# Attention output projection and normalisation rewritten channel-major: per-half steps with weights stationary, a per-partition bias and a transpose back, plus respaced steps and DMA queues

A Trainium2 kernel in Tile, reviewed for correctness before it was run.

## The reference

~~~python
import numpy as np
import jax
import jax.numpy as jnp
def _softmax(x, axis=-1):
    return jax.nn.softmax(x, axis=axis)
def _gelu(x):
    return jax.nn.gelu(x, approximate=True)
def _silu(x):
    return jax.nn.silu(x)
def _sigmoid(x):
    return jax.nn.sigmoid(x)
def _layernorm(x, axis=-1, eps=1e-05):
    m = jnp.mean(x, axis=axis, keepdims=True)
    v = jnp.var(x, axis=axis, keepdims=True)
    return (x - m) / jnp.sqrt(v + eps)
def _scatter_add(tgt, idx, src, axis=0):
    return tgt.at[idx].add(src)
def _segment_sum(src, seg, n):
    return jax.ops.segment_sum(src, seg, n)
kernel_name = 'mk_prb_d1_jaxref_r8_3d8673'
def setup_inputs(seed: int=0):
    np.random.seed(seed)
    _w = jnp.asarray
    def _L0_attn_setup():
        import jax, jax.numpy as jnp
        import numpy as np
        from jax import lax
        SPLIT = 8
        DIM = 16
        EPS = 1e-05
        def _branch(q, k, v, cw, cb, H_sp, W_sp, Hg, Wg):
            B, N, C = q.shape
            hd = C
            scale = hd ** (-0.5)
            wsz = H_sp * W_sp
            nh, nw = (Hg // H_sp, Wg // W_sp)
            def part(t):
                t = t.reshape(B, nh, H_sp, nw, W_sp, C).transpose(0, 1, 3, 2, 4, 5)
                return t.reshape(-1, wsz, 1, hd).transpose(0, 2, 1, 3)
            vimg = v.reshape(B, nh, H_sp, nw, W_sp, C).transpose(0, 1, 3, 5, 2, 4)
            vimg = vimg.reshape(-1, C, H_sp, W_sp)
            lepe = lax.conv_general_dilated(vimg, cw, (1, 1), [(1, 1), (1, 1)], dimension_numbers=('NCHW', 'OIHW', 'NCHW'), feature_group_count=C)
            lepe = lepe + cb[None, :, None, None]
            lepe = lepe.reshape(-1, 1, hd, wsz).transpose(0, 1, 3, 2)
            vw = vimg.reshape(-1, 1, hd, wsz).transpose(0, 1, 3, 2)
            attn = jax.nn.softmax(part(q) * scale @ jnp.swapaxes(part(k), -1, -2), axis=-1)
            out = attn @ vw + lepe
            out = out.transpose(0, 2, 1, 3).reshape(B, nh, nw, H_sp, W_sp, C)
            out = out.transpose(0, 1, 3, 2, 4, 5).reshape(B, N, C)
            return out
        key = jax.random.key(seed)
        ks = jax.random.split(key, 8)
        B, H, W = (8, 256, 256)
        d = DIM
        h = d // 2
        return {'x': jax.random.normal(ks[0], (B, H, W), jnp.float32), 'qkv_w': jax.random.normal(ks[1], (d, 3 * d), jnp.float32) * d ** (-0.5), 'conv_w0': jax.random.normal(ks[2], (h, 1, 3, 3), jnp.float32) * 0.3, 'conv_b0': jax.random.normal(ks[3], (h,), jnp.float32) * 0.02, 'conv_w1': jax.random.normal(ks[4], (h, 1, 3, 3), jnp.float32) * 0.3, 'conv_b1': jax.random.normal(ks[5], (h,), jnp.float32) * 0.02, 'proj_w': jax.random.normal(ks[6], (d, d), jnp.float32) * d ** (-0.5), 'proj_b': jax.random.normal(ks[7], (d,), jnp.float32) * 0.02, 'ln_w': jnp.ones((d,), jnp.float32), 'ln_b': jnp.zeros((d,), jnp.float32)}
    _L0_attn_in = _L0_attn_setup()
    def _L0_ffn_setup():
        import jax, jax.numpy as jnp
        import numpy as np
        H = 256
        I = 176
        E = 16
        G = 4
        TOPK_GROUP = 2
        TOP_K = 6
        N_SHARED = 2
        SCALE_FACTOR = 2.5
        B, S = (2, 256)
        def _gate(hs_flat, gate_weight, bias):
            T = hs_flat.shape[0]
            logits = hs_flat @ gate_weight.T
            scores = jax.nn.sigmoid(logits)
            scores_for_choice = scores + bias[None, :]
            gs = scores_for_choice.reshape(T, G, E // G)
            group_scores = jnp.sum(jax.lax.top_k(gs, 2)[0], axis=-1)
            _, group_idx = jax.lax.top_k(group_scores, TOPK_GROUP)
            group_mask = jnp.zeros((T, G), scores.dtype).at[jnp.arange(T)[:, None], group_idx].set(1.0)
            score_mask = jnp.repeat(group_mask, E // G, axis=1)
            tmp_scores = jnp.where(score_mask > 0, scores_for_choice, 0.0)
            _, topk_idx = jax.lax.top_k(tmp_scores, TOP_K)
            topk_weight = jnp.take_along_axis(scores, topk_idx, axis=1)
            topk_weight = topk_weight / (jnp.sum(topk_weight, axis=-1, keepdims=True) + 1e-20)
            topk_weight = topk_weight * SCALE_FACTOR
            return (topk_idx, topk_weight)
        key = jax.random.key(seed)
        ks = jax.random.split(key, 8)
        scale = 0.01
        SI = I * N_SHARED
        return {'hidden_states': jax.random.normal(ks[0], (B, S, H), jnp.float32), 'gate_weight': jax.random.uniform(ks[1], (E, H), jnp.float32, -0.05, 0.05), 'e_score_correction_bias': jnp.zeros((E,), jnp.float32), 'gate_proj': jax.random.normal(ks[2], (E, I, H), jnp.float32) * scale, 'up_proj': jax.random.normal(ks[3], (E, I, H), jnp.float32) * scale, 'down_proj': jax.random.normal(ks[4], (E, H, I), jnp.float32) * scale, 'shared_gate_w': jax.random.normal(ks[5], (SI, H), jnp.float32) * scale, 'shared_up_w': jax.random.normal(ks[6], (SI, H), jnp.float32) * scale, 'shared_down_w': jax.random.normal(ks[7], (H, SI), jnp.float32) * scale}
    _L0_ffn_in = _L0_ffn_setup()
    _d = {'L0_attn_x': _L0_attn_in['x'], 'L0_attn_qkv_w': _L0_attn_in['qkv_w'], 'L0_attn_conv_w0': _L0_attn_in['conv_w0'], 'L0_attn_conv_b0': _L0_attn_in['conv_b0'], 'L0_attn_conv_w1': _L0_attn_in['conv_w1'], 'L0_attn_conv_b1': _L0_attn_in['conv_b1'], 'L0_attn_proj_w': _L0_attn_in['proj_w'], 'L0_attn_proj_b': _L0_attn_in['proj_b'], 'L0_attn_ln_w': _L0_attn_in['ln_w'], 'L0_attn_ln_b': _L0_attn_in['ln_b'], 'L0_ffn_gate_weight': _L0_ffn_in['gate_weight'], 'L0_ffn_e_score_correction_bias': _L0_ffn_in['e_score_correction_bias'], 'L0_ffn_gate_proj': _L0_ffn_in['gate_proj'], 'L0_ffn_up_proj': _L0_ffn_in['up_proj'], 'L0_ffn_down_proj': _L0_ffn_in['down_proj'], 'L0_ffn_shared_gate_w': _L0_ffn_in['shared_gate_w'], 'L0_ffn_shared_up_w': _L0_ffn_in['shared_up_w'], 'L0_ffn_shared_down_w': _L0_ffn_in['shared_down_w']}
    _x0 = _d['L0_attn_x']
    _d['L0_attn_x'] = jax.random.normal(jax.random.fold_in(jax.random.key(seed), 1), (2, 1024, 256), dtype=_x0.dtype)
    del _x0
    return _d
def reference(L0_attn_x, L0_attn_qkv_w, L0_attn_conv_w0, L0_attn_conv_b0, L0_attn_conv_w1, L0_attn_conv_b1, L0_attn_proj_w, L0_attn_proj_b, L0_attn_ln_w, L0_attn_ln_b, L0_ffn_gate_weight, L0_ffn_e_score_correction_bias, L0_ffn_gate_proj, L0_ffn_up_proj, L0_ffn_down_proj, L0_ffn_shared_gate_w, L0_ffn_shared_up_w, L0_ffn_shared_down_w):
    def _L0_attn_ref(x, qkv_w, conv_w0, conv_b0, conv_w1, conv_b1, proj_w, proj_b, ln_w, ln_b):
        import jax, jax.numpy as jnp
        import numpy as np
        from jax import lax
        SPLIT = 8
        DIM = 16
        EPS = 1e-05
        def _branch(q, k, v, cw, cb, H_sp, W_sp, Hg, Wg):
            B, N, C = q.shape
            hd = C
            scale = hd ** (-0.5)
            wsz = H_sp * W_sp
            nh, nw = (Hg // H_sp, Wg // W_sp)
            def part(t):
                t = t.reshape(B, nh, H_sp, nw, W_sp, C).transpose(0, 1, 3, 2, 4, 5)
                return t.reshape(-1, wsz, 1, hd).transpose(0, 2, 1, 3)
            vimg = v.reshape(B, nh, H_sp, nw, W_sp, C).transpose(0, 1, 3, 5, 2, 4)
            vimg = vimg.reshape(-1, C, H_sp, W_sp)
            lepe = lax.conv_general_dilated(vimg, cw, (1, 1), [(1, 1), (1, 1)], dimension_numbers=('NCHW', 'OIHW', 'NCHW'), feature_group_count=C)
            lepe = lepe + cb[None, :, None, None]
            lepe = lepe.reshape(-1, 1, hd, wsz).transpose(0, 1, 3, 2)
            vw = vimg.reshape(-1, 1, hd, wsz).transpose(0, 1, 3, 2)
            attn = jax.nn.softmax(part(q) * scale @ jnp.swapaxes(part(k), -1, -2), axis=-1)
            out = attn @ vw + lepe
            out = out.transpose(0, 2, 1, 3).reshape(B, nh, nw, H_sp, W_sp, C)
            out = out.transpose(0, 1, 3, 2, 4, 5).reshape(B, N, C)
            return out
        B, H, W = x.shape
        Hg, Wg = (H // 4, W // 4)
        C = DIM
        tok = x.reshape(B, H * W // C, C)
        qkv = (tok @ qkv_w).reshape(B, -1, 3, C)
        q, k, v = (qkv[:, :, 0], qkv[:, :, 1], qkv[:, :, 2])
        h = C // 2
        x1 = _branch(q[..., :h], k[..., :h], v[..., :h], conv_w0, conv_b0, 1, SPLIT, Hg, Wg)
        x2 = _branch(q[..., h:], k[..., h:], v[..., h:], conv_w1, conv_b1, SPLIT, 1, Hg, Wg)
        att = jnp.concatenate([x1, x2], axis=-1) @ proj_w + proj_b
        mu = att.mean(-1, keepdims=True)
        var = ((att - mu) ** 2).mean(-1, keepdims=True)
        normed = (att - mu) * lax.rsqrt(var + EPS) * ln_w + ln_b
        tok = tok + normed
        return jnp.transpose(tok, (0, 2, 1)).reshape(B, H, W)
    def _L0_ffn_ref(hidden_states, gate_weight, e_score_correction_bias, gate_proj, up_proj, down_proj, shared_gate_w, shared_up_w, shared_down_w):
        import jax, jax.numpy as jnp
        import numpy as np
        H = 256
        I = 176
        E = 16
        G = 4
        TOPK_GROUP = 2
        TOP_K = 6
        N_SHARED = 2
        SCALE_FACTOR = 2.5
        B, S = (2, 256)
        def _gate(hs_flat, gate_weight, bias):
            T = hs_flat.shape[0]
            logits = hs_flat @ gate_weight.T
            scores = jax.nn.sigmoid(logits)
            scores_for_choice = scores + bias[None, :]
            gs = scores_for_choice.reshape(T, G, E // G)
            group_scores = jnp.sum(jax.lax.top_k(gs, 2)[0], axis=-1)
            _, group_idx = jax.lax.top_k(group_scores, TOPK_GROUP)
            group_mask = jnp.zeros((T, G), scores.dtype).at[jnp.arange(T)[:, None], group_idx].set(1.0)
            score_mask = jnp.repeat(group_mask, E // G, axis=1)
            tmp_scores = jnp.where(score_mask > 0, scores_for_choice, 0.0)
            _, topk_idx = jax.lax.top_k(tmp_scores, TOP_K)
            topk_weight = jnp.take_along_axis(scores, topk_idx, axis=1)
            topk_weight = topk_weight / (jnp.sum(topk_weight, axis=-1, keepdims=True) + 1e-20)
            topk_weight = topk_weight * SCALE_FACTOR
            return (topk_idx, topk_weight)
        b, s, h = hidden_states.shape
        hs = hidden_states.reshape(-1, h)
        T = hs.shape[0]
        topk_idx, topk_weight = _gate(hs, gate_weight, e_score_correction_bias)
        comb = jnp.zeros((T, E), hs.dtype).at[jnp.arange(T)[:, None], topk_idx].add(topk_weight)
        out = jnp.zeros_like(hs)
        for e in range(E):
            g = hs @ gate_proj[e].T
            u = hs @ up_proj[e].T
            inter = jax.nn.silu(g) * u
            out = out + comb[:, e:e + 1] * (inter @ down_proj[e].T)
        y = out.reshape(b, s, h)
        sg = hidden_states @ shared_gate_w.T
        su = hidden_states @ shared_up_w.T
        shared_out = jax.nn.silu(sg) * su @ shared_down_w.T
        return y + shared_out
    x = L0_attn_x
    xn = _layernorm(x, axis=-1)
    x = x + _L0_attn_ref(xn, L0_attn_qkv_w, L0_attn_conv_w0, L0_attn_conv_b0, L0_attn_conv_w1, L0_attn_conv_b1, L0_attn_proj_w, L0_attn_proj_b, L0_attn_ln_w, L0_attn_ln_b) + _L0_ffn_ref(xn, L0_ffn_gate_weight, L0_ffn_e_score_correction_bias, L0_ffn_gate_proj, L0_ffn_up_proj, L0_ffn_down_proj, L0_ffn_shared_gate_w, L0_ffn_shared_up_w, L0_ffn_shared_down_w)
    return x
_drawn_inputs = setup_inputs
def setup_inputs(seed=0):
    import zlib
    import numpy as np
    out = dict(_drawn_inputs(seed))
    spreads = {'L0_attn_ln_w': (1.0, 0.2),
     'L0_attn_ln_b': (0.0, 0.1),
     'L0_ffn_e_score_correction_bias': (0.0, 0.8)}
    factors = {'L0_attn_conv_b1': 3.861,
     'L0_attn_proj_b': 2.912,
     'L0_ffn_gate_weight': 8.0,
     'L0_ffn_gate_proj': 8.0,
     'L0_ffn_up_proj': 8.0,
     'L0_ffn_down_proj': 8.0,
     'L0_ffn_shared_gate_w': 8.0,
     'L0_ffn_shared_up_w': 8.0,
     'L0_ffn_shared_down_w': 8.0,
     'L0_attn_conv_b0': 3.847}
    for name, (base, spread) in spreads.items():
        noise = np.random.default_rng([zlib.crc32(name.encode()), seed]).standard_normal(out[name].shape)
        drawn = base * np.exp(spread * noise) if base else spread * noise
        out[name] = jnp.asarray(drawn.astype(out[name].dtype))
    for name, factor in factors.items():
        out[name] = (out[name] * factor).astype(out[name].dtype)
    return out
~~~

## The kernel before

This version passed the check below.

Parts that the change does not touch are left out, as marked.

~~~python
from contextlib import ExitStack
import concourse.bass as bass
import concourse.tile as tile
from concourse import mybir
from concourse._compat import with_exitstack
from concourse.masks import make_identity
F32 = mybir.dt.float32
F16 = mybir.dt.float16
BF16 = mybir.dt.bfloat16
I32 = mybir.dt.int32
AF = mybir.ActivationFunctionType
ALU = mybir.AluOpType
AX = mybir.AxisListType
PE = mybir.EngineType.PE
DVE = mybir.EngineType.DVE
ACT = mybir.EngineType.Activation
PSUM = bass.MemoryType.PSUM
DRAM = bass.MemoryType.DRAM
P = 128
B, H, W = 2, 1024, 256
C = 16
HD = 8
WIN = 8
NW = 4
E, I = 16, 176
HI = I // 2
NG, PER = 4, 4
TOPG, TOPK = 2, 6
SCALE = 2.5
EPS = 1e-5
UNITS = E * I
NCH = 25
ROUTED = UNITS // P
NBLK = 4
TB = 512
ROWS = B * H
NTL = ROWS // P
ROW = W + E
NX = 32
EARLY = 4
KEYBITS = 13
@with_exitstack
def csw_block_moe(ctx: ExitStack, tc: tile.TileContext, x, qkv_w, conv_w0, conv_b0, conv_w1, conv_b1,
                  proj_w, proj_b, ln_w, ln_b, gate_w, e_bias, w1, w2, out):
    nc = tc.nc
    const = ctx.enter_context(tc.tile_pool(name="const", bufs=1))
    big = ctx.enter_context(tc.tile_pool(name="big", bufs=1))
    work = ctx.enter_context(tc.tile_pool(name="work", bufs=1))
    small = ctx.enter_context(tc.tile_pool(name="small", bufs=2))
    route = ctx.enter_context(tc.tile_pool(name="route", bufs=1))
    dram = ctx.enter_context(tc.tile_pool(name="dram", bufs=1, space=DRAM))
    ps_u = ctx.enter_context(tc.tile_pool(name="ps_u", bufs=3, space=PSUM))
    ps_t = ctx.enter_context(tc.tile_pool(name="ps_t", bufs=1, space=PSUM))
    ps_m = ctx.enter_context(tc.tile_pool(name="ps_m", bufs=2, space=PSUM))
    def by_hl(t):
        return t.rearrange("(p l) d -> p l d", l=16)
    x_rows = x.rearrange("b r d -> (b r) d")
    xx = big.tile([P, 16, ROW], F32, name="xx", tag="xx")
    for g in range(4):
        (nc.sync if g % 2 == 0 else nc.scalar).dma_start(out=xx[:, 4 * g : 4 * g + 4, 0:W],
                                                         in_=by_hl(x_rows)[:, 4 * g : 4 * g + 4, :])
    ident = const.tile([P, P], F32, name="ident")
    make_identity(nc, ident)
    eps = const.tile([P, 1], F32, name="eps")
    nc.vector.memset(eps, EPS)
    gw = const.tile([P, 2, E], F32, name="gw")
    nc.sync.dma_start(out=gw, in_=gate_w.rearrange("(h p) e -> p h e", p=P))
    def spread(name, v):
        t = const.tile([P, v.shape[0]], F32, name=name)
        nc.gpsimd.dma_start(out=t, in_=v.partition_broadcast(P))
        return t
    ebias = spread("ebias", e_bias)
    def counted(name, pattern, mult, dtypes, base=0):
        n = pattern[-1][1]
        ints = small.tile([P, n], I32, name=name + "_i", tag=f"ints{n}")
        nc.gpsimd.iota(ints, pattern=pattern, base=base, channel_multiplier=mult)
        out_ = []
        for d in dtypes:
            t = const.tile([P, n], d, name=f"{name}_{len(out_)}")
            nc.vector.tensor_copy(t, ints)
            out_.append(t)
        return out_
    (row_h,) = counted("row", [[1, P]], 0, [F16])
    row_f, row_i = counted("srow", [[1, 16]], 0, [F32, F16])
    (part_no,) = counted("part", [[0, 1]], 1, [F32])
    one_f = const.tile([P, 1], F32, name="one_f")
    nc.vector.memset(one_f, 1.0)
    row_no, row_noh = counted("nat", [[1, 16]], 16, [F32, F16])
    ones = const.tile([P, P], BF16, name="ones")
    nc.vector.memset(ones, 1.0)
    again = const.tile([P, 16, 16], F32, name="again")
    nc.vector.memset(again, 1.0)
    nc.vector.memset(again[:, :, 0:1], 0.0)
    top = const.tile([P, E], I32, name="top")
    nc.vector.memset(top, 1 << (KEYBITS - 1))
    w1s = big.tile([P, 2, 2, UNITS], F32, name="w1s")
    w2s = big.tile([HI, 2, E, W], F32, name="w2s")
    room = big.tile([P, 4096], F32, name="room", tag="oT")
    NS = NCH - ROUTED
    w1h = room[:, 0 : 4 * NS * P].rearrange("p (a h n) -> p a h n", a=2, h=2)
    w2h = room[:, 4 * NS * P : 4 * NS * P + NS * W].rearrange("p (m d) -> p m d", m=NS)
    hmr = room[:, 4 * NS * P + NS * W : 4 * NS * P + NS * W + 3 * TB].rearrange("p (m n) -> p m n", m=3)
    lower = room[:, 4096 - E * E :].rearrange("p (e f) -> p e f", e=E)
    nc.gpsimd.memset(lower, 1.0)
# ... lines 105 to 110 left out
    for m in range(NS):
        nc.sync.dma_start(out=w1h[:, :, :, P * m : P * m + P], in_=w1[ROUTED + m])
        nc.sync.dma_start(out=w2h[:, m], in_=w2[ROUTED + m])
    for m in range(ROUTED):
        nc.sync.dma_start(out=w1s[:, :, :, P * m : P * m + P], in_=w1[m])
    for s in range(2):
        for q in range(4):
            nc.sync.dma_start(out=w2s[:, s, 4 * q : 4 * q + 4, :],
                              in_=w2_flat[0:UNITS].rearrange("(e s p) d -> s p e d", s=2, p=HI)[s, :, 4 * q : 4 * q + 4])
    lw = spread("lw", ln_w)
    lb = spread("lb", ln_b)
    pb = spread("pb", proj_b)
    qpT = const.tile([4 * C, C], F32, name="qpT")
    nc.gpsimd.dma_start(out=qpT[0 : 3 * C, :], in_=qkv_w.rearrange("i k -> k i"))
    nc.gpsimd.dma_start(out=qpT[3 * C : 4 * C, :], in_=proj_w.rearrange("i k -> k i"))
    wvT = const.tile([C, C], F32, name="wvT")
    nc.gpsimd.dma_start(out=wvT, in_=qkv_w.rearrange("i k -> k i")[2 * C : 3 * C, :])
    tp = const.tile([C, 5], F32, name="tp")
# ... lines 129 to 133 left out
    cbc = const.tile([C, 1], F32, name="cbc")
    nc.gpsimd.dma_start(out=cbc[0:HD, :], in_=conv_b0.unsqueeze(1))
    nc.gpsimd.dma_start(out=cbc[HD:C, :], in_=conv_b1.unsqueeze(1))
    band = const.tile([P, 3, 8], F32, name="band")
    nc.gpsimd.memset(band, 1.0)
    for d, shift in enumerate((0, 1, -1)):
        nc.gpsimd.affine_select(out=band[:, d, :], in_=band[:, d, :], pattern=[[-C, 8]], compare_op=ALU.is_ge,
                                fill=0.0, base=C * shift, channel_multiplier=1)
        nc.gpsimd.affine_select(out=band[:, d, :], in_=band[:, d, :], pattern=[[C, 8]], compare_op=ALU.is_ge,
                                fill=0.0, base=C - 1 - C * shift, channel_multiplier=-1)
    xw_d = dram.tile([ROWS, ROW], F32, name="xw_d")
    pre_d = dram.tile([ROWS, W], F32, name="pre_d")
    xnT = big.tile([P, 2, 16, P], F32, name="xnT")
    for g in range(4):
        rows = [xx[:, 4 * g + l, 0:W] for l in range(4)]
        st = small.tile([P, 4, 6], F32, name="st")
        mv = small.tile([P, 4, 2], F32, name="mv")
# ... lines 151 to 154 left out
        rs = small.tile([P, 4], F32, name="rs")
        nc.scalar.activation(rs, mv[:, :, 1], AF.Sqrt, bias=eps)
        nc.vector.reciprocal(rs, rs)
        for l in range(4):
            nc.vector.tensor_scalar(rows[l], rows[l], mv[:, l, 0:1], rs[:, l : l + 1], op0=ALU.subtract, op1=ALU.mult)
        for h in range(2):
            pt = ps_m.tile([P, 4, P], F32, tag="m", name="pt")
            for l in range(4):
                nc.tensor.transpose(pt[:, l, :], rows[l][:, P * h : P * h + P], ident)
            to = xnT[:, h, 4 * g : 4 * g + 4, :]
            if h == 0:
                nc.scalar.copy(to, pt)
            else:
                nc.vector.tensor_copy(to, pt)
    pl = ps_m.tile([P, 16, E], F32, tag="m", name="pl")
    for c in range(16):
        for h in range(2):
            nc.tensor.matmul(pl[:, c, :], lhsT=xnT[:, h, c, :], rhs=gw[:, h, :], start=(h == 0), stop=(h == 1))
    def shared_steps():
        ysh = big.tile([P, 16, W], F32, name="ysh", tag="ysum")
        hms = {}
        def up(k, m):
            if m == 0:
                nc.scalar.dma_start(out=ysh[:, 4 * k : 4 * k + 4, :], in_=by_hl(x_rows)[:, 4 * k : 4 * k + 4, :])
            pg = ps_u.tile([P, TB], F32, tag="u", name="pg")
            pu = ps_u.tile([P, TB], F32, tag="u", name="pu") if m % 2 else ps_t.tile([P, TB], F32, tag="y1", name="pu")
            for half, ps in ((0, pg), (1, pu)):
                for h in range(2):
                    nc.tensor.matmul(ps, lhsT=w1h[:, half, h, P * m : P * m + P],
                                     rhs=xnT[:, h, 4 * k : 4 * k + 4, :].rearrange("p l q -> p (l q)"), start=(h == 0),
                                     stop=(h == 1))
            hm = hmr[:, m]
# ... lines 187 to 189 left out
        def down(k, c):
            py = ps_t.tile([P, W], F32, tag=("y0", "h")[c % 2], name="py", padded_shape=[P, TB])
            for m in range(3):
                nc.tensor.matmul(py, lhsT=hms[k, m][:, P * c : P * c + P], rhs=w2h[:, m], start=(m == 0), stop=(m == 2))
            to = ysh[:, 4 * k + c, :]
            nc.vector.tensor_tensor(to, to, py, ALU.add)
            if c == 3:
                nc.sync.dma_start(out=by_hl(pre_d)[:, 4 * k : 4 * k + 4, :], in_=ysh[:, 4 * k : 4 * k + 4, :])
        for k in range(NBLK):
            for m in range(NS):
                up(k, m)
                yield
            for c in range(4):
                down(k, c)
                yield
    share = shared_steps()
    def meanwhile(n=1):
# ... lines 207 to 209 left out
    tmp = work.tile([P, 8, 16, E], F32, tag="qk", name="tmp")
    sc, ch, above, level, nth, wt, t6, t7 = (tmp[:, n] for n in range(8))
    nc.scalar.activation(sc, pl, AF.Sigmoid)
    nc.vector.tensor_tensor(ch, sc, ebias.unsqueeze(1).to_broadcast(full), ALU.add)
# ... lines 214 to 229 left out
    gt = work.tile(gfull, F32, tag="v", name="gt")
    eq = work.tile(gfull, F32, tag="xo", name="eq")
# ... lines 232 to 242 left out
    top8 = route.tile([P, 16, 8], F32, name="top8")
# ... lines 244 to 246 left out
    need = route.tile([P, 16], F32, name="need")
    nc.vector.tensor_tensor(above, ch, sixth, ALU.is_gt)
    nc.vector.tensor_tensor(level, ch, sixth, ALU.is_equal)
    nc.vector.tensor_reduce(out=need, in_=above, axis=AX.X, op=ALU.add)
    nc.vector.tensor_scalar(need, need, -1.0, float(TOPK), op0=ALU.mult, op1=ALU.add)
    def scan(to, of):
        flat = [t.rearrange("p a b -> p (a b)") for t in (to, again, of)]
        nc.vector.tensor_tensor_scan(flat[0], flat[1], flat[2], 0.0, op0=ALU.mult, op1=ALU.add)
    meanwhile(1)
    scan(nth, level)
    nc.vector.tensor_tensor(nth, nth, need.unsqueeze(2).to_broadcast(full), ALU.is_le)
    nc.vector.tensor_tensor(nth, nth, level, ALU.mult)
    sel = above
    nc.vector.tensor_tensor(sel, sel, nth, ALU.add)
    meanwhile(1)
    ws = route.tile([P, 16], F32, name="ws")
# ... lines 263 to 268 left out
    for g in range(4):
        nc.sync.dma_start(out=by_hl(xw_d)[:, 4 * g : 4 * g + 4, :], in_=xx[:, 4 * g : 4 * g + 4, :])
    meanwhile(1)
    nsel = route.tile([P, E], F32, name="nsel")
    nselb = route.tile([P, E], BF16, name="nselb")
    nc.vector.tensor_reduce(out=nsel, in_=sel.rearrange("p c e -> p e c"), axis=AX.X, op=ALU.add)
    nc.vector.tensor_copy(nselb, nsel)
    pn_ = ps_m.tile([P, E], F32, tag="m", name="pn_")
    nc.tensor.matmul(pn_, lhsT=ones, rhs=nselb, start=True, stop=True)
    count = route.tile([P, E], F32, name="count")
    nc.vector.tensor_copy(count, pn_)
# ... lines 280 to 285 left out
    rank = route.tile([P, E], F32, name="rank")
    ranki = route.tile([P, 2, E], I32, name="ranki")
    bit = route.tile([P, E], F32, name="bit")
# ... lines 289 to 292 left out
    key = route.tile([P, 16], F32, name="key")
# ... lines 294 to 296 left out
    kb = work.tile([P, 16, P], F32, tag="prod", name="kb")
    for q in range(4):
        pk = ps_m.tile([P, 4, P], F32, tag="m", name="pk")
        for l in range(4):
            c = 4 * q + l
            nc.tensor.transpose(pk[:, l, :], key[:, c : c + 1].to_broadcast([P, P]), ident)
        nc.scalar.copy(kb[:, 4 * q : 4 * q + 4, :], pk)
    meanwhile(2)
    kbf = kb.rearrange("p c q -> p (c q)")
    pos = route.tile([P, 16], F32, name="pos")
    for c in range(16):
        if c % 5 in (1, 3):
            junk = work.tile([P, ROWS], BF16, tag="xo", name="junk")
            nc.scalar.activation(junk, kbf, AF.Sign, bias=key[:, c : c + 1], scale=-1.0, accum_out=pos[:, c : c + 1])
            nc.vector.tensor_scalar(pos[:, c : c + 1], pos[:, c : c + 1], float(ROWS - 1), 0.5, op0=ALU.add, op1=ALU.mult)
        else:
            junk = work.tile([P, ROWS], BF16, tag="v", name="junk")
# ... lines 314 to 316 left out
    cut = route.tile([P, 3, 16], I32, name="cut")
    place = route.tile([P, 2, 16], F16, name="place")
# ... lines 319 to 322 left out
    ohp = work.tile([P, 16, P], F16, tag="v", name="ohp")
    oht = work.tile([P, 2, 16, NTL], F16, tag="prod", name="oht")
    selh = route.tile([P, 16, E], F16, name="selh")
    nc.vector.tensor_copy(selh, sel)
    wide, flat = [P, 16, P], [P, 16, NTL]
    nc.vector.tensor_tensor(oht[:, 0], row_i.unsqueeze(1).to_broadcast(flat), place[:, 0].unsqueeze(2).to_broadcast(flat),
                            ALU.is_equal)
    nc.vector.tensor_tensor(ohp, row_h.unsqueeze(1).to_broadcast(wide), place[:, 1].unsqueeze(2).to_broadcast(wide),
                            ALU.is_equal)
    nc.vector.tensor_tensor(oht[:, 1], oht[:, 0], row_noh.unsqueeze(2).to_broadcast(flat), ALU.mult)
    pof = ps_m.tile([P, NTL], F32, tag="m", name="pof")
    for c in range(16):
        nc.tensor.matmul(pof, lhsT=ohp[:, c, :], rhs=oht[:, 1, c, :], start=(c == 0), stop=(c == 15))
    phas = ps_m.tile([NTL, E], F32, tag="m", name="phas")
    for c in range(16):
        nc.tensor.matmul(phas, lhsT=oht[:, 0, c, :], rhs=selh[:, c, :], start=(c == 0), stop=(c == 15))
    of = route.tile([P, NTL], I32, name="of")
    nc.vector.tensor_copy(of, pof)
    diag = route.tile([NTL, NTL, E], BF16, name="diag")
    has = route.tile([NTL, E], F32, name="has")
    nc.vector.tensor_scalar(has, phas, 0.0, None, op0=ALU.is_gt)
    nc.vector.tensor_tensor(diag, has.unsqueeze(1).to_broadcast([NTL, NTL, E]),
                            ident[0:NTL, 0:NTL].unsqueeze(2).to_broadcast([NTL, NTL, E]), ALU.mult)
    pf = ps_m.tile([P, NTL, E], F32, tag="m", name="pf")
    nc.tensor.matmul(pf.rearrange("p t e -> p (t e)"), lhsT=ones[0:NTL, :], rhs=diag.rearrange("p t e -> p (t e)"),
                     start=True, stop=True)
    fl, nth2, more = level, nth, wt
    nc.vector.tensor_copy(fl, pf)
# ... lines 351 to 353 left out
    first = work.tile(six, F32, tag="prod", name="first")
    nc.vector.tensor_tensor(first, nth2.unsqueeze(2).to_broadcast(six),
                            row_f[:, 1 : TOPK + 1].unsqueeze(1).unsqueeze(3).to_broadcast(six), ALU.is_equal)
    firstb = work.tile(six, BF16, tag="xo", name="firstb")
    nc.vector.tensor_copy(firstb, first)
    nc.vector.tensor_tensor(first, first, row_f.unsqueeze(1).unsqueeze(2).to_broadcast(six), ALU.mult)
    e6f = route.tile([P, NTL, TOPK], F32, name="e6f")
    nc.vector.tensor_reduce(out=e6f.rearrange("p t k -> p (t k)"), in_=first.rearrange("p t k e -> p (t k) e"), axis=AX.X,
                            op=ALU.add)
    e6 = route.tile([1, NTL * TOPK], I32, name="e6")
    nc.vector.tensor_copy(e6, e6f[0:1].rearrange("p t k -> p (t k)"))
    pair_i = work.tile([P, NTL, E], I32, tag="sg", name="pair_i", bufs=2)
# ... lines 366 to 368 left out
    nc.vector.tensor_scalar(more, nth2, float(TOPK), None, op0=ALU.is_gt)
    upto = above
    nc.vector.tensor_tensor_scan(upto.rearrange("p t e -> p (t e)"), one_f.to_broadcast([P, NTL * E]),
                                 more.rearrange("p t e -> p (t e)"), 0.0, op0=ALU.mult, op1=ALU.add)
    xnum = route.tile([P, 4], F32, name="xnum")
    left = route.tile([1, 1], I32, name="left")
# ... lines 375 to 378 left out
    px = ps_m.tile([1, 2, P], F32, tag="m", name="px")
    for q in range(2):
# ... lines 381 to 384 left out
        nc.vector.tensor_reduce(out=xnum[:, q : q + 1], in_=more.rearrange("p t e -> p (t e)"), axis=AX.X, op=ALU.add)
        nc.tensor.matmul(px[:, q, :], lhsT=xnum[:, q : q + 1], rhs=ident, start=True, stop=True)
    NXM = NTL * (E - TOPK)
    xrow = route.tile([1, 3, NXM], I32, name="xrow")
# ... lines 389 to 395 left out
    def weights_prepared():
        qp8 = work.tile([4 * C, 8, C], F32, tag="sg", name="qp8", bufs=2)
        nc.vector.tensor_copy(qp8, qpT.unsqueeze(1).to_broadcast([4 * C, 8, C]))
        pqp = ps_m.tile([P, 4 * C], F32, tag="m", name="pqp")
        nc.tensor.transpose(pqp, qp8.rearrange("k t c -> k (t c)"), ident[0 : 4 * C, 0 : 4 * C])
        qprep = const.tile([P, 4 * C], F32, name="qprep")
        nc.vector.tensor_copy(qprep, pqp)
        qrep, prep = qprep[:, 0 : 3 * C], qprep[:, 3 * C : 4 * C]
        wq = const.tile([P, 3, 8, C], F32, name="wq")
        for s in range(3):
            nc.vector.tensor_tensor(wq[:, s], qrep[:, C * s : C * s + C].unsqueeze(1).to_broadcast([P, 8, C]),
                                    band[:, 0, :].unsqueeze(2).to_broadcast([P, 8, C]), ALU.mult)
        def centred(v):
            m = small.tile([P, 1], F32, tag="cm", name="cm")
            nc.vector.tensor_reduce(out=m, in_=v, axis=AX.X, op=ALU.add)
            nc.vector.tensor_scalar(m, m, 1.0 / C, None, op0=ALU.mult)
            nc.vector.tensor_scalar(v, v, m, None, op0=ALU.subtract)
        centred(prep)
        centred(pb)
        wp = const.tile([P, 8, C], F32, name="wp")
        nc.vector.tensor_tensor(wp, prep.unsqueeze(1).to_broadcast([P, 8, C]),
                                band[:, 0, :].unsqueeze(2).to_broadcast([P, 8, C]), ALU.mult)
        rd = const.tile([C, 5, C], F32, name="rd")
        nc.vector.tensor_tensor(rd, prep[0:C, :].unsqueeze(1).to_broadcast([C, 5, C]),
                                tp.unsqueeze(2).to_broadcast([C, 5, C]), ALU.mult)
        wvr = work.tile([C, 2, 8, C], F32, tag="xd", name="wvr", bufs=2)
        nc.vector.tensor_copy(wvr[:, 0], wvT.unsqueeze(1).to_broadcast([C, 8, C]))
        nc.vector.tensor_copy(wvr[:, 1].rearrange("p t c -> p (t c)"), cbc.to_broadcast([C, P]))
        pm = ps_m.tile([P, 6, C], F32, tag="m", name="pm")
        nc.tensor.matmul(pm[:, 0:5, :].rearrange("p d c -> p (d c)"), lhsT=wvr[:, 0].rearrange("p t c -> p (t c)"),
                         rhs=rd.rearrange("p d c -> p (d c)"), start=True, stop=True)
        nc.tensor.matmul(pm[:, 5, :], lhsT=wvr[:, 1].rearrange("p t c -> p (t c)"), rhs=prep[0:C, :], start=True,
                         stop=True)
        nc.vector.tensor_tensor(pb, pb, pm[:, 5, :], ALU.add)
        mm = const.tile([P, 5, C], F32, name="mm")
        nc.vector.tensor_copy(mm, pm[:, 0:5, :])
        lp = const.tile([P, 3, 8, C], F32, name="lp")
        part = work.tile([P, 2, 8, C], F32, tag="xo", name="part")
        def banded(to, tap, d):
            nc.vector.tensor_tensor(to, mm[:, tap, :].unsqueeze(1).to_broadcast([P, 8, C]),
                                    band[:, d, :].unsqueeze(2).to_broadcast([P, 8, C]), ALU.mult)
        banded(lp[:, 0], 1, 0)
        banded(part[:, 0], 0, 1)
        banded(part[:, 1], 2, 2)
        banded(lp[:, 1], 3, 0)
        banded(lp[:, 2], 4, 0)
        nc.vector.tensor_tensor(lp[:, 0], lp[:, 0], part[:, 0], ALU.add)
        nc.vector.tensor_tensor(lp[:, 0], lp[:, 0], part[:, 1], ALU.add)
        return wq, wp, lp
    wq, wp, lp = weights_prepared()
    oT = big.tile([P, 4, 2, 4, P], F32, name="oT", tag="oT")
    def attention(b, h):
        steps = []
        qk = work.tile([P, 2, 2, 8, WIN, HD], F32, tag="qk", name=f"qk{b}{h}")
        v = work.tile([P, 2, 8, HD, WIN], F32, tag="v", name=f"v{b}{h}")
        s = work.tile([P, 16, WIN, WIN], F32, tag="f1024", name=f"s{b}{h}", bufs=3)
        o = work.tile([P, 16, WIN, HD], F32, tag="f1024", name=f"o{b}{h}", bufs=3)
        xo = work.tile([P, 8, 8, C], F32, tag="xo", name=f"xo{b}{h}")
        sums = small.tile([P, 16, WIN], F32, name=f"sums{b}{h}", tag="sums")
        rows = work.tile([P, 8, P], F32, tag="f1024", name=f"rows{b}{h}", bufs=3)
        full = [P, NW, WIN, WIN, HD]
        def gather():
            for i in range(2):
                nc.scalar.copy(rows[:, 4 * i : 4 * i + 4].rearrange("p i (w r) -> p i w r", r=4),
                               xnT[:, h, :, 64 * b : 64 * b + 64].rearrange("p (i r) (w u) -> p u i w r", r=4, u=2)[:, i])
        def project(i):
            pq = ps_m.tile([P, 3, 8, C], F32, tag="m", name="pq")
            nc.tensor.matmul(pq.rearrange("p s t c -> p (s t c)"), lhsT=rows[:, i],
                             rhs=wq.rearrange("p s t c -> p (s t c)"), start=True, stop=True)
            nc.scalar.copy(qk[:, :, 0, i], pq[:, 0:2, :, 0:HD])
            nc.scalar.copy(qk[:, :, 1, :, i], pq[:, 0:2, :, HD:C])
            nc.scalar.copy(v[:, 0, i], pq[:, 2, :, 0:HD].rearrange("p t c -> p c t"))
            nc.scalar.copy(v[:, 1, :, :, i], pq[:, 2, :, HD:C])
        def scores(n):
            pr = work.tile([P, NW, WIN, WIN, HD], F32, tag="prod", name="pr")
# ... lines 471 to 474 left out
        def softmax():
            top = small.tile([P, P], F32, tag="top", name="top")
# ... lines 477 to 482 left out
        def values(n):
            pr = work.tile([P, NW, WIN, HD, WIN], F32, tag="prod", name="pv")
# ... lines 485 to 488 left out
        def divide():
            for br in range(2):
                to = xo[:, :, :, HD * br : HD * br + HD]
                if br:
                    to = to.rearrange("p i t c -> p t i c")
                nc.vector.tensor_tensor(to, o[:, 8 * br : 8 * br + 8],
                                        sums[:, 8 * br : 8 * br + 8, :].unsqueeze(3).to_broadcast([P, 8, WIN, HD]),
                                        ALU.mult)
        def transposed(i):
            po = ps_m.tile([P, 4, P], F32, tag="m", name="po")
            for j in range(4):
                nc.tensor.transpose(po[:, j, :], xo[:, i + j].rearrange("p t c -> p (t c)"), ident)
            to = oT.rearrange("p g h r (b w i) -> p g h b i w r", b=B, i=2)[:, :, h, b, i // 4]
            nc.scalar.copy(to, po.rearrange("p j (w r) -> p j w r", r=4))
        steps.append(gather)
        for i in range(8):
            steps.append(lambda i=i: project(i))
        for n in range(0, 16, NW):
            steps.append(lambda n=n: scores(n))
        steps.append(softmax)
        for n in range(0, 16, NW):
            steps.append(lambda n=n: values(n))
        steps.append(divide)
        for i in (0, 4):
            steps.append(lambda i=i: transposed(i))
        return steps
    def edges():
        xe = [work.tile([P, 4, 2, P], F32, tag=tag, name="xe") for tag in ("v", "xo")]
        for t in xe:
            nc.gpsimd.memset(t, 0.0)
        pairs = xnT.rearrange("p h l (q e) -> p l h q e", e=2)
        for h in range(2):
            above, below = (t[:, :, h].rearrange("p l (q e) -> p l q e", e=2) for t in xe)
            nc.vector.tensor_copy(above[:, :, :, 1], pairs[:, 12:16, h, :, 0])
            nc.vector.tensor_copy(below[:, :, :, 0], pairs[:, 0:4, h, :, 1])
        return xe
    def attended(g, xe, att):
        a = work.tile([P, 64, C], F32, tag="f1024", name="a", bufs=3)
        sq = work.tile([P, 64, C], F32, tag="f1024", name="sq", bufs=3)
        xr = work.tile([P, 4, W], F32, tag="f1024", name="xr", bufs=3)
        nc.sync.dma_start(out=xr, in_=by_hl(xw_d)[:, 4 * g : 4 * g + 4, 0:W])
        wide = [P, 64, C]
        for u in range(2):
            pp = ps_m.tile([P, 2, 2, P], F32, tag="m", name="pp")
            for l in range(2):
                hl = 4 * g + 2 * u + l
                for h in range(2):
                    terms = [(xnT[:, h, hl, :], lp[:, 0]),
                             (xnT[:, h, hl - 4, :] if hl >= 4 else xe[0][:, hl, h], lp[:, 1]),
                             (xnT[:, h, hl + 4, :] if hl < 12 else xe[1][:, hl - 12, h], lp[:, 2])]
                    terms.append((oT[:, g, h, 2 * u + l], wp))
                    for n, (l_, r_) in enumerate(terms):
                        nc.tensor.matmul(pp[:, l, h, :], lhsT=l_, rhs=r_.rearrange("p t c -> p (t c)"), start=(n == 0),
                                         stop=(n == len(terms) - 1))
            nc.vector.tensor_tensor(a[:, 32 * u : 32 * u + 32], pp.rearrange("p l h (t c) -> p (l h t) c", c=C),
                                    pb.unsqueeze(1).to_broadcast([P, 32, C]), ALU.add)
        nc.scalar.activation(sq, a, AF.Square)
        var = small.tile([P, 64], F32, tag="var", name="var")
        nc.vector.tensor_reduce(out=var, in_=sq, axis=AX.X, op=ALU.add)
        nc.scalar.activation(var, var, AF.Sqrt, bias=eps, scale=1.0 / C)
        nc.vector.reciprocal(var, var)
        nc.vector.tensor_tensor(a, a, var.unsqueeze(2).to_broadcast(wide), ALU.mult)
        nc.vector.tensor_tensor(a, a, lw.unsqueeze(1).to_broadcast(wide), ALU.mult)
        nc.vector.tensor_tensor(a, a, lb.unsqueeze(1).to_broadcast(wide), ALU.add)
        for m in range(2):
            cols = [t[:, :, 8 * m : 8 * m + 8].rearrange("p n c -> p c n")
                    for t in (a, xr.rearrange("p l (t c) -> p (l t) c", c=C))]
            nc.vector.tensor_tensor(att[m][:, :, 64 * g : 64 * g + 64], cols[0], cols[1], ALU.add)
    xsT = big.tile([P, NTL, 2, P], F32, name="xsT", tag="xx")
    ysum = big.tile([P, NTL, W], F32, name="ysum", tag="ysum")
    nc.gpsimd.memset(ysum[:, EARLY:NTL, :], 0.0)
    wsrt = route.tile([P, 1 + NTL * E], F32, name="wsrt")
    nc.vector.memset(wsrt[:, 0:1], 0.0)
    w6 = route.tile([P, NTL * TOPK], F32, name="w6")
    st_ = {}
    def sorted_tile(t):
        xg = work.tile([P, ROW], F32, tag="xg", name="xg", bufs=3)
        nc.gpsimd.indirect_dma_start(out=xg, out_offset=None, in_=xw_d[:, :],
                                     in_offset=bass.IndirectOffsetOnAxis(ap=of[:, t : t + 1], axis=0))
        px_ = ps_m.tile([P, 2, P], F32, tag="m", name="px_")
        for h in range(2):
            nc.tensor.transpose(px_[:, h, :], xg[:, P * h : P * h + P], ident)
        nc.scalar.copy(xsT[:, t], px_)
        w = wsrt[:, 1 + E * t : 1 + E * t + E]
        nc.vector.tensor_copy(w, xg[:, W:ROW])
        wf = small.tile([P, TOPK, E], F32, tag="wf", name="wf")
        nc.vector.tensor_tensor(wf, firstb[:, t], w.unsqueeze(1).to_broadcast([P, TOPK, E]), ALU.mult)
        nc.vector.tensor_reduce(out=w6[:, TOPK * t : TOPK * t + TOPK], in_=wf, axis=AX.X, op=ALU.add)
    def number(ap, engine, top_):
        return nc.values_load(ap, engines=[engine], min_val=0, max_val=top_,
                              skip_runtime_bounds_check_because="made from a count below it")
    def up(s, lhs, e, w):
        pu = ps_u.tile([P, 2, I], F32, tag="u", name="pr_u")
        for h in range(2):
            nc.tensor.matmul(pu, lhsT=lhs[:, h, :], rhs=w1s[:, :, h, bass.ds(e * I, I)], start=(h == 0), stop=(h == 1))
        sg = work.tile([P, I], F32, tag="sg", name="sg", bufs=2, padded_shape=[P, P + P])
        nc.scalar.activation(sg, pu[:, 0, :], AF.Silu)
        hm = work.tile([P, I], F32, tag="hm", name="hm", bufs=3)
        nc.vector.scalar_tensor_tensor(hm, sg, w, pu[:, 1, :], op0=ALU.mult, op1=ALU.mult)
        return hm
    def hidden(hm):
        ph = ps_t.tile([HI, 2, P], F32, tag="h", name="ph", padded_shape=[HI, 4, P])
        for s in range(2):
            nc.tensor.transpose(ph[:, s, :], hm[:, HI * s : HI * s + HI], ident)
        hT = work.tile([HI, 2, P], F32, tag="hT", name="hT", bufs=2)
        nc.scalar.copy(hT, ph)
        return hT
    def down(py, hT, e, start, stop):
        for s in range(2):
            nc.tensor.matmul(py, lhsT=hT[:, s, :], rhs=w2s[:, s].rearrange("p e d -> p (e d)")[:, bass.ds(e * W, W)],
                             start=start and s == 0, stop=stop and s == 1)
    def sum_tile(n):
        return ps_t.tile([P, W], F32, tag=f"y{n % 2}", name="pr_y", padded_shape=[P, TB])
    def picked(of_, t, name):
        to = work.tile([P, 2, P], F32, tag="xd", name=name, bufs=2)
        nc.scalar.copy(to.rearrange("p h q -> p (h q)"), of_.rearrange("p t h q -> p (t h q)")[:, bass.ds(t * W, W)])
        return to
    sums = {}
    def slots():
        def six_of(t):
            for k in range(TOPK):
                n = TOPK * t + k
                yield ("six", t, k), xsT[:, t], (lambda n=n: number(e6[0:1, n : n + 1], PE, E - 1)), w6[:, n : n + 1]
        for t in range(EARLY):
            yield from six_of(t)
        for n in range(NX):
            lhs = picked(xsT, number(xrow[0:1, 1, n : n + 1], ACT, NTL - 1), "xd")
            pair = number(xrow[0:1, 0, n : n + 1], DVE, NTL * E)
            yield ("extra", n, 0), lhs, (lambda n=n: number(xrow[0:1, 2, n : n + 1], PE, E - 1)), wsrt[:, bass.ds(pair, 1)]
        for t in range(EARLY, NTL):
            yield from six_of(t)
    def finished(what, hT, e):
        kind, n, k = what
        if kind == "six":
# ... lines 623 to 625 left out
            if k == TOPK - 1:
                py = sums.pop(n)
                if n < EARLY:
                    nc.scalar.copy(ysum[:, n, :], py)
                else:
                    nc.vector.tensor_tensor(ysum[:, n, :], ysum[:, n, :], py, ALU.add)
                done_tiles.append(n)
        else:
            py = sum_tile(n)
            down(py, hT, e, True, True)
            t = number(xrow[0:1, 1, n : n + 1], DVE, NTL - 1)
            to = ysum.rearrange("p t d -> p (t d)")[:, bass.ds(t * W, W)]
            nc.vector.tensor_tensor(to, to, py, ALU.add)
    done_tiles = []
    def added(t):
        nc.gpsimd.indirect_dma_start(out=out.rearrange("b r d -> (b r) d"),
                                     out_offset=bass.IndirectOffsetOnAxis(ap=of[:, t : t + 1], axis=0),
                                     in_=ysum[:, t, :], in_offset=None, compute_op=ALU.add)
    att = []
    def attention_steps():
        for b in range(B):
            for h in range(2):
                for step in attention(b, h):
                    step()
                    yield
        xe = edges()
        att.extend(work.tile([P, 8, W], F32, tag=tag, name="att") for tag in ("prod", "qk"))
        for g in range(4):
            attended(g, xe, att)
            yield
        for k in range(NBLK):
            part = work.tile([P, 4, W], F32, tag="f1024", name="part", bufs=3)
            to = att[k // 2][:, 4 * (k % 2) : 4 * (k % 2) + 4]
            for b in range(B):
                (nc.sync if b == 0 else nc.scalar).dma_start(
                    out=part[64 * b : 64 * b + 64],
                    in_=pre_d[H * b + 256 * k : H * b + 256 * k + 256, :].rearrange("(c p) d -> p c d", p=64))
            nc.vector.tensor_tensor(to, to, part, ALU.add)
            for b in range(B):
                (nc.sync if b == 0 else nc.scalar).dma_start(
                    out=out[b, 256 * k : 256 * k + 256, :].rearrange("(c p) d -> p c d", p=64),
                    in_=to[64 * b : 64 * b + 64])
            yield
    walk = attention_steps()
    total, done, walking, spread_over = 2 * B * 21 + 4 + NBLK, 0, True, 112
    for t in range(NTL):
        sorted_tile(t)
    pipe, issued = [], 0
    source = slots()
    nslots = NTL * TOPK + NX
    for i in range(nslots + 4):
        entry = next(source, None)
        if entry is not None:
            what, lhs, expert, w = entry
            e = expert()
            pipe.append([what, e, up(i, lhs, e, w)])
        else:
            pipe.append(None)
        if i >= 2 and pipe[i - 2] is not None:
            pipe[i - 2].append(hidden(pipe[i - 2][2]))
        if i >= 3 and pipe[i - 3] is not None:
            finished(pipe[i - 3][0], pipe[i - 3][3], pipe[i - 3][1])
        while walking and done * spread_over <= (i + 1) * total:
            walking = next(walk, "over") != "over"
            done += 1
        if not walking:
            ready = [t for t in done_tiles if t >= EARLY or i >= EARLY * TOPK + NX + 4]
            for t in ready[:1]:
# ... lines 694 to 701 left out
    with tc.For_i(0, count_, 1) as n:
# ... lines 703 to 707 left out
        py = sum_tile(0)
        down(py, hidden(hm), e, True, True)
        ys = work.tile([P, W], F32, tag="sg", name="ys", bufs=2)
        to = small.tile([P, 1], I32, tag="to", name="to")
        nc.scalar.copy(ys, py)
        nc.scalar.copy(to, of[:, bass.ds(t, 1)])
        nc.gpsimd.indirect_dma_start(out=out.rearrange("b r d -> (b r) d"),
                                     out_offset=bass.IndirectOffsetOnAxis(ap=to[:, 0:1], axis=0), in_=ys,
                                     in_offset=None, compute_op=ALU.add)
def kernel(**inputs):
# ... lines 718 to 720 left out
    def given(name):
        return np.ascontiguousarray(inputs[name])
    def up_rows(routed, shared):
        w = np.concatenate([given(routed).reshape(-1, W), given(shared)], axis=0)
        w = np.concatenate([w, np.zeros((NCH * P - w.shape[0], W), w.dtype)], axis=0)
        return w.reshape(NCH, P, 2, P).transpose(0, 3, 2, 1)
    w1 = np.stack([up_rows("L0_ffn_gate_proj", "L0_ffn_shared_gate_w"),
                   up_rows("L0_ffn_up_proj", "L0_ffn_shared_up_w")], axis=2)
# ... lines 729 to 749 left out
    for name, a in host.items():
        a = np.ascontiguousarray(a)
        arrays[f"in_{name}_dram"] = a
        args.append(nc.dram_tensor(f"in_{name}_dram", a.shape, mybir.dt.from_np(a.dtype), kind="ExternalInput").ap())
    args.append(nc.dram_tensor("out_dram", (B, H, W), F32, kind="ExternalOutput").ap())
    with tile.TileContext(nc) as tc:
        csw_block_moe(tc, *args)
    r = run_bass_kernel_spmd(nc, [arrays], core_ids=[0])
    return r.results[0]["out_dram"]
~~~

## The change

The combined convolution and projection step used to load each 128-token slab as the stationary operand and stream 128 weight columns past it, costing 64 small fp32 matmuls per group of four rows' blocks and halves. It now keeps `lp` and `wp` stationary and streams 512 tokens per matmul, so each (g, h) half needs four matmuls. The result has channels on partitions, so the projection bias becomes a per-partition column `pbc` applied by ScalarE, and four PE transposes bring the tokens back to partitions for the normalisation. Attention work is cut into eight finer steps, paced to finish earlier among the expert slots, and the final loads and stores leave the ScalarE queue.

~~~diff
--- before.py
+++ after.py
@@ -426,8 +426,14 @@
                          rhs=rd.rearrange("p d c -> p (d c)"), start=True, stop=True)
         nc.tensor.matmul(pm[:, 5, :], lhsT=wvr[:, 1].rearrange("p t c -> p (t c)"), rhs=prep[0:C, :], start=True,
                          stop=True)
         nc.vector.tensor_tensor(pb, pb, pm[:, 5, :], ALU.add)
+        ppb = ps_m.tile([P, P], F32, tag="m", name="ppb")
+        pb8 = work.tile([P, 8, C], F32, tag="sg", name="pb8", bufs=2)
+        nc.vector.tensor_copy(pb8, pb.unsqueeze(1).to_broadcast([P, 8, C]))
+        nc.tensor.transpose(ppb, pb8.rearrange("p t c -> p (t c)"), ident)
+        pbc = const.tile([P, 1], F32, name="pbc")
+        nc.vector.tensor_copy(pbc, ppb[:, 0:1])
         mm = const.tile([P, 5, C], F32, name="mm")
         nc.vector.tensor_copy(mm, pm[:, 0:5, :])
         lp = const.tile([P, 3, 8, C], F32, name="lp")
         part = work.tile([P, 2, 8, C], F32, tag="xo", name="part")
@@ -440,10 +446,10 @@
         banded(lp[:, 1], 3, 0)
         banded(lp[:, 2], 4, 0)
         nc.vector.tensor_tensor(lp[:, 0], lp[:, 0], part[:, 0], ALU.add)
         nc.vector.tensor_tensor(lp[:, 0], lp[:, 0], part[:, 1], ALU.add)
-        return wq, wp, lp
-    wq, wp, lp = weights_prepared()
+        return wq, wp, lp, pbc
+    wq, wp, lp, pbc = weights_prepared()
     oT = big.tile([P, 4, 2, 4, P], F32, name="oT", tag="oT")
     def attention(b, h):
         steps = []
         qk = work.tile([P, 2, 2, 8, WIN, HD], F32, tag="qk", name=f"qk{b}{h}")
@@ -512,49 +518,54 @@
         for i in (0, 4):
             steps.append(lambda i=i: transposed(i))
         return steps
     def edges():
-        xe = [work.tile([P, 4, 2, P], F32, tag=tag, name="xe") for tag in ("v", "xo")]
+        xe = [work.tile([P, 2, 4, P], F32, tag=tag, name="xe") for tag in ("v", "xo")]
         for t in xe:
             nc.gpsimd.memset(t, 0.0)
         pairs = xnT.rearrange("p h l (q e) -> p l h q e", e=2)
         for h in range(2):
-            above, below = (t[:, :, h].rearrange("p l (q e) -> p l q e", e=2) for t in xe)
+            above, below = (t[:, h].rearrange("p l (q e) -> p l q e", e=2) for t in xe)
             nc.vector.tensor_copy(above[:, :, :, 1], pairs[:, 12:16, h, :, 0])
             nc.vector.tensor_copy(below[:, :, :, 0], pairs[:, 0:4, h, :, 1])
         return xe
-    def attended(g, xe, att):
-        a = work.tile([P, 64, C], F32, tag="f1024", name="a", bufs=3)
-        sq = work.tile([P, 64, C], F32, tag="f1024", name="sq", bufs=3)
-        xr = work.tile([P, 4, W], F32, tag="f1024", name="xr", bufs=3)
-        nc.sync.dma_start(out=xr, in_=by_hl(xw_d)[:, 4 * g : 4 * g + 4, 0:W])
-        wide = [P, 64, C]
-        for u in range(2):
-            pp = ps_m.tile([P, 2, 2, P], F32, tag="m", name="pp")
-            for l in range(2):
-                hl = 4 * g + 2 * u + l
-                for h in range(2):
-                    terms = [(xnT[:, h, hl, :], lp[:, 0]),
-                             (xnT[:, h, hl - 4, :] if hl >= 4 else xe[0][:, hl, h], lp[:, 1]),
-                             (xnT[:, h, hl + 4, :] if hl < 12 else xe[1][:, hl - 12, h], lp[:, 2])]
-                    terms.append((oT[:, g, h, 2 * u + l], wp))
-                    for n, (l_, r_) in enumerate(terms):
-                        nc.tensor.matmul(pp[:, l, h, :], lhsT=l_, rhs=r_.rearrange("p t c -> p (t c)"), start=(n == 0),
-                                         stop=(n == len(terms) - 1))
-            nc.vector.tensor_tensor(a[:, 32 * u : 32 * u + 32], pp.rearrange("p l h (t c) -> p (l h t) c", c=C),
-                                    pb.unsqueeze(1).to_broadcast([P, 32, C]), ALU.add)
-        nc.scalar.activation(sq, a, AF.Square)
-        var = small.tile([P, 64], F32, tag="var", name="var")
+    def attended(g, h, xe, att):
+        if h == 0:
+            xr = work.tile([P, 4, W], F32, tag="f1024", name="xr", bufs=3)
+            nc.sync.dma_start(out=xr, in_=by_hl(xw_d)[:, 4 * g : 4 * g + 4, 0:W])
+            room_ = [work.tile([P, 2, TB], F32, tag="f1024", name=name, bufs=3) for name in ("a", "sq")]
+            xrs[g] = [xr] + room_
+        xr, a_, sq_ = xrs[g]
+        pp = ps_m.tile([P, 4, P], F32, tag="m", name="pp")
+        terms = [(lp[:, 0], xnT[:, h, 4 * g : 4 * g + 4, :]),
+                 (lp[:, 1], xnT[:, h, 4 * g - 4 : 4 * g, :] if g > 0 else xe[0][:, h]),
+                 (lp[:, 2], xnT[:, h, 4 * g + 4 : 4 * g + 8, :] if g < 3 else xe[1][:, h]),
+                 (wp, oT[:, g, h])]
+        for n, (l_, r_) in enumerate(terms):
+            nc.tensor.matmul(pp.rearrange("p l q -> p (l q)"), lhsT=l_.rearrange("p t c -> p (t c)"),
+                             rhs=r_.rearrange("p l q -> p (l q)"), start=(n == 0), stop=(n == len(terms) - 1))
+        aT = a_[:, h].rearrange("p (l q) -> p l q", l=4)
+        nc.scalar.activation(aT, pp, AF.Identity, bias=pbc)
+        pa = ps_m.tile([P, 4, P], F32, tag="m", name="pa")
+        for l in range(4):
+            nc.tensor.transpose(pa[:, l, :], aT[:, l, :], ident)
+        rows_a = pa.rearrange("p l (t c) -> p (l t) c", c=C)
+        wide = [P, 32, C]
+        sq, a = (t[:, h].rearrange("p (n c) -> p n c", c=C) for t in (sq_, a_))
+        nc.scalar.activation(sq, rows_a, AF.Square)
+        var = small.tile([P, 32], F32, tag="var", name="var")
         nc.vector.tensor_reduce(out=var, in_=sq, axis=AX.X, op=ALU.add)
         nc.scalar.activation(var, var, AF.Sqrt, bias=eps, scale=1.0 / C)
         nc.vector.reciprocal(var, var)
-        nc.vector.tensor_tensor(a, a, var.unsqueeze(2).to_broadcast(wide), ALU.mult)
+        nc.vector.tensor_tensor(a, rows_a, var.unsqueeze(2).to_broadcast(wide), ALU.mult)
         nc.vector.tensor_tensor(a, a, lw.unsqueeze(1).to_broadcast(wide), ALU.mult)
         nc.vector.tensor_tensor(a, a, lb.unsqueeze(1).to_broadcast(wide), ALU.add)
         for m in range(2):
-            cols = [t[:, :, 8 * m : 8 * m + 8].rearrange("p n c -> p c n")
-                    for t in (a, xr.rearrange("p l (t c) -> p (l t) c", c=C))]
-            nc.vector.tensor_tensor(att[m][:, :, 64 * g : 64 * g + 64], cols[0], cols[1], ALU.add)
+            to = att[m].rearrange("p n (l d) -> p n l d", d=16)[:, :, 4 * g : 4 * g + 4, 8 * h : 8 * h + 8]
+            one = a.rearrange("p (l t) c -> p c l t", t=8)[:, 8 * m : 8 * m + 8]
+            two = xr.rearrange("p l (t c) -> p c l t", c=C)[:, 8 * m : 8 * m + 8, :, 8 * h : 8 * h + 8]
+            nc.vector.tensor_tensor(to, one, two, ALU.add)
+    xrs = {}
     xsT = big.tile([P, NTL, 2, P], F32, name="xsT", tag="xx")
     ysum = big.tile([P, NTL, W], F32, name="ysum", tag="ysum")
     nc.gpsimd.memset(ysum[:, EARLY:NTL, :], 0.0)
     wsrt = route.tile([P, 1 + NTL * E], F32, name="wsrt")
@@ -650,25 +661,26 @@
                     yield
         xe = edges()
         att.extend(work.tile([P, 8, W], F32, tag=tag, name="att") for tag in ("prod", "qk"))
         for g in range(4):
-            attended(g, xe, att)
-            yield
+            for h in range(2):
+                attended(g, h, xe, att)
+                yield
         for k in range(NBLK):
             part = work.tile([P, 4, W], F32, tag="f1024", name="part", bufs=3)
             to = att[k // 2][:, 4 * (k % 2) : 4 * (k % 2) + 4]
             for b in range(B):
-                (nc.sync if b == 0 else nc.scalar).dma_start(
+                nc.sync.dma_start(
                     out=part[64 * b : 64 * b + 64],
                     in_=pre_d[H * b + 256 * k : H * b + 256 * k + 256, :].rearrange("(c p) d -> p c d", p=64))
             nc.vector.tensor_tensor(to, to, part, ALU.add)
             for b in range(B):
-                (nc.sync if b == 0 else nc.scalar).dma_start(
+                nc.sync.dma_start(
                     out=out[b, 256 * k : 256 * k + 256, :].rearrange("(c p) d -> p c d", p=64),
                     in_=to[64 * b : 64 * b + 64])
             yield
     walk = attention_steps()
-    total, done, walking, spread_over = 2 * B * 21 + 4 + NBLK, 0, True, 112
+    total, done, walking, spread_over = 2 * B * 21 + 8 + NBLK, 0, True, 98
     for t in range(NTL):
         sorted_tile(t)
     pipe, issued = [], 0
     source = slots()
~~~

## The check

The check is the build for the chip, then a run in the instruction-level simulator with its race detector on. The run must end, and the outputs must be finite and agree with the reference within bounds. The ways it can end:

A. it passes
B. a data race: two accesses to the same memory (SBUF, PSUM or DRAM) that nothing orders, a PSUM bank conflict among them
C. a semaphore race: a wait that different increments can meet, or an increment or clear that is not ordered with a wait and can change what the wait sees
D. deadlock or hang: instructions wait on each other for ever, whether the build finds the cycle, the simulator stops, or the run times out
E. NaN or inf turns up in an output or on the way
F. wrong values: finite, but they differ from the reference by more than the check allows
G. a read of memory that was never written or still holds another tile's data, or an access out of bounds
H. the build refuses the kernel: no space, an operand or instruction that the hardware rules do not allow, or a check of the builder such as low-precision accumulation
I. the chip stops the program with an error

## The review, before the run

**Matmul orientation.** The old product was out[q, (t c)] = Σ xnT[k, q]·lp[k, (t c)]. The new one has `lhsT=l_.rearrange("p t c -> p (t c)")` and the tokens as `rhs`, which gives the exact transpose. Each operand is [128, 128] against [128, 4·128]. The output `pp` is 512 fp32, exactly one bank, the limit given in the Trainium skill, "PSUM — Partial Sum Buffer". The four matmuls all cover the whole bank, with `start` only at n = 0.

**Neighbour terms.** The old `hl - 4` with hl = 4g + l becomes the slice `4 * g - 4 : 4 * g`, and `xe[0]` at g = 0. The old `hl + 4` becomes `4 * g + 4 : 4 * g + 8`, and `xe[1]` at g = 3. `xe` is now [P, 2, 4, P], and both `edges` and `attended` index it as `[:, h]`. `oT[:, g, h]` is [P, 4, P], contiguous.

**Bias.** `pb` holds the same 16 values on every partition: it was spread, centred, and then increased by `pm[:, 5, :]`, whose stationary operand is `cbc` broadcast. `pb8` repeats it eight times and the transpose puts `pb[c]` on partition 16t + c. That matches the (t c) output partitions. `pbc` is copied after the add, so it has the final value. Identity with a [P, 1] bias computes in + bias.

**PSUM slots, tag "m", two buffers.** In `weights_prepared`, `pm` is still live when `ppb` is written. That makes two tiles, and `pqp` is finished by then. In `attended` the order is pp, pa, pp, pa. The second `pp` reuses the first one's slot after the Identity activation has read it. No other "m" tile is written between these, because the expert pipeline uses `ps_u` and `ps_t`. Banks total 3 + 3 + 2 = 8, unchanged.

**Reads of `pa`.** ScalarE reads it for Square and VectorE reads it for the scaling multiply. The multiply needs `var`, which comes from `sq`, so the two reads are ordered. That multiply has one PSUM input, within the limit on the same PSUM page.

**Reuse of `a_[:, h]`.** It first holds `aT`, read by four transposes, and is then overwritten by `a`. The overwrite reads `rows_a`, which those transposes produce, so it cannot run early.

**SBUF slots, tag "f1024", three buffers.** `xr`, `a_`, `sq_` take all three at h = 0 and live through h = 1. Nothing else of that tag is first written between the two halves. Only group g + 1 or `part` waits for a release, and each depends only on earlier work, so there is no cycle. `pb8` is a third "sg" tile with two slots; `pair_i` was allocated for the routing stage and `qp8` is done once transposed. This is the least visible place, since `pair_i`'s readers are left out. The tile's name and position tie it to the `xrow` building that precedes `weights_prepared`.

**Space.** `pbc` adds one column. `var` shrinks from 64 to 32 floats in each of two buffers, so the total falls.

**Residual layout.** The old position in `att[m]` was 64g + 16l + 8h + t. The new `to` gives 16(4g + l) + 8h + t, the same. `one`, `two` and `to` are all [P, 8, 4, 8] with three free dimensions, as `divide` already uses with br = 1. All 256 columns are covered over g and h. Both inputs start at partition 0.

**Numerics.** Everything stays fp32. Centring still comes from `prep` and `pb`, so the sum of squares divided by C is the variance. The reduction is over 16 channels for 32 tokens.

**Step counts.** There are 21 steps × 4 + 8 + 4 = 96 = `total`. The closing call happens when 96·98 ≤ (i + 1)·96, at i = 97, inside the 132 trips. Early tiles become eligible for `added` only at i ≥ 60. The last extra slot, index 55, finishes at i = 58, so no partial `ysum` row is added.

**Stores.** Moving both halves of the `part` loads and `out` stores to `nc.sync` changes the issuer only. The accumulate into `out` still follows through tracked dependencies, as before.

The place that deserves the least trust is the earlier end of the walk, with lines 694–701 unseen. The number of `added` calls still fits: 35 trips remain for 16 tiles.

Chances: A 91%, B 2%, C 1%, D 2%, E 0.5%, F 2%, G 0.5%, H 1%, I 0%.

Forecast: A

## The result

The version passed the check. It also gave the right result on a Trainium2 chip.

## Which parts matter

Each of these was run through the same check:

- the change without its part at lines 665 to 670 (from `(nc.sync if b == 0 else nc.scalar).dma_start(`) of the kernel before: passed the check

## Why

The version passed the check and gave the right result on the chip. Apart from one run with a part left out, the reasons below come from reading the code; none of the slips named was run.

**Layout.** With `lhsT=l_.rearrange("p t c -> p (t c)")` and the tokens as `rhs`, the product is the exact transpose of the old one. Four `nc.tensor.transpose(pa[:, l, :], aT[:, l, :], ident)` bring the tokens back to partitions. The residual add writes column 16(4g + l) + 8h + t, equal to the old 64g + 16l + 8h + t. Swapping h and l in the view of `to` would have given finite wrong values.

**Neighbour slabs.** `xe` became `[P, 2, 4, P]`, and both users index it `[:, h]`. Left at `[P, 4, 2, P]`, that slice would hold 2·128 columns against the 4·128 of `pp`.

**Bias.** `pbc` must carry `pb[c]` on partition 16t + c. `pb8` repeats the 16 values eight times before the transpose. Its copy stands after `nc.vector.tensor_tensor(pb, pb, pm[:, 5, :], ALU.add)`; taken before that line it would lack the convolution bias.

**PSUM.** One 512-column fp32 group fills a bank, and `start=(n == 0)` opens one group per bank. `ps_m` has two slots. In the preparation, `pm` and `ppb` are live together; in a step, `pp` is finished before `pa` is written, since the transposes into `pa` read what the Identity activation made from `pp`. ScalarE's Square and VectorE's multiply both read `pa`, but the multiply needs `var`, which is made from `sq`, so the reads are ordered.

**In-place reuse.** `a_[:, h]` holds `aT` first and the normalised rows later. The overwriting multiply reads `rows_a`, which the four transposes of `aT` produce, so it cannot come early.

**SBUF slots.** `xr`, `a` and `sq` take all three "f1024" slots at h = 0 and are read again at h = 1. A fourth tile of that tag first written in the h = 0 half would have had to wait for a release whose last readers stand later, in the h = 1 half.

**Pacing and stores.** Lines 665 to 670 of the kernel before, counted back from the marker at 694, cover the `out` stores and the line that sets `total` and `spread_over`. The run without that part passed. It had 96 steps under the old values, `total` 92 and `spread_over` 112, so the closing call falls where 96·112 ≤ (i + 1)·92, at i = 116. That leaves 16 trips for 16 tiles, assuming the left-out lines 694 to 701 issue one tile per trip. The shipped values end at i = 97 and leave 35 trips. Neither the new pacing nor the single queue for the stores is needed for a pass.

**Not settled.** The run changes stores and pacing together, so it does not separate them. The `part` loads stayed on `nc.sync` in it, so their move was not tested alone. What the left-out lines do with a tile still waiting after the last trip is not shown. Whether the version is faster is not shown.

## On a chip

For this version the result answers the question as far as the run made there goes: it was also right on a Trainium2 chip. A simulator pass by itself would leave open the chip's real timing. Two engines meeting in one PSUM bank, which the Trainium skill, "PSUM — Partial Sum Buffer", describes as wrong data with an error status, is among the races the check looks for; here the `var` dependency orders the two readers of `pa`. Nothing shown gives the run time.

## The review in hindsight

The forecast was right. The deciding step was tracing the transposed product through to the residual add: "The old position in `att[m]` was 64g + 16l + 8h + t", shown equal to the new one, together with the slot counts for "m" and "f1024".

The place it trusted least, the end of the walk, was worked out with numbers: i = 97 and 35 trips for 16 tiles. The run without lines 665 to 670 restored the old pacing values, with which the same count for 96 steps gives i = 116 and 16 trips, and it still passed. That place had more room than the distrust suggested, though the left-out lines keep the margin from being exact.

One real flaw lies in the intent, not in the review: it gives 64 small matmuls per group. The old loops give 2 (`u`) · 2 (`l`) · 2 (`h`) · 4 terms = 32 per g, against 8 matmuls and 8 transposes now. The forecast does not rest on it.

## What to carry to other kernels

When a matmul's stationary and moving operands are swapped, follow every consumer of the result: a bias added before any transpose back moves from columns to partitions, and the final column formula should be written out for the old and new code and compared. When a step is split in two and its tiles live across both halves, count the slots of each tag and look for another first write in between. When the number of yields changes, recompute the trip at which the walk ends and the trips left for the work gated on it; here the new steps passed with both the old and the new pacing values.
